# A change to a kernel

A Trainium2 kernel in raw Bass. Each change is traced through the code before it is run; then its result is given, and at the end why.

## The inputs

The reference program's inputs, by name, type and shape:

~~~text
x: float32 [8, 112, 512]
ctx_2048: float32 [8, 375, 512]
L0_attn_W_K: float32 [16, 128, 512]
L0_attn_W_Q: float32 [16, 128, 512]
L0_attn_W_V: float32 [16, 128, 512]
L0_attn_W_O: float32 [512, 2048]
L0_xattn_Wq: float32 [512, 512]
L0_xattn_Wk: float32 [512, 512]
L0_xattn_Wv: float32 [512, 512]
L0_ffn_gate_w: float32 [8, 512]
L0_ffn_expert_gate: float32 [8, 352, 512]
L0_ffn_expert_up: float32 [8, 352, 512]
L0_ffn_expert_down: float32 [8, 512, 352]
L0_ffn_shared_gate: float32 [704, 512]
L0_ffn_shared_up: float32 [704, 512]
L0_ffn_shared_down: float32 [512, 704]
~~~

## The kernel

This version passes the check below. Parts that the changes do not touch are left out, as marked.

~~~python
from contextlib import ExitStack
import concourse.bass as bass
from concourse import mybir
F32 = mybir.dt.float32
F32R = mybir.dt.float32r
U32 = mybir.dt.uint32
ALU = mybir.AluOpType
ACT = mybir.ActivationFunctionType
X = mybir.AxisListType.X
NB, T, D, NT = 8, 112, 512, 896
HT = NT // 2
KC = 4
NH, DH = 16, 128
M, MC, MS = 375, 3, 125
XH = 16
VW = 32
NE, NI = 8, 352
NS = 6
BS = 128
NBLK = (2 * NT + NE * (BS - 1)) // BS
NP, NO = 7, 7
NSL = NP + NO
RW = D + 2
# ... lines 24 to 26 left out
NA = 7
# ... lines 28 to 30 left out
LNE = 1e-5
# ... lines 32 to 38 stand in the diff
    def __init__(self, sem, keys, step):
        self.sem, self.keys, self.step, self.fired = sem, list(keys), step, 0
# ... lines 41 to 43 left out
    def did(self, key):
        assert self.keys[self.fired] == key, (key, self.keys[self.fired])
        self.fired += 1
        return self.sem, self.step
# ... lines 48 to 55 left out
class Once:
    def __init__(self, eng):
        self.eng, self.seen = eng, {}
    def wait_ge(self, sem, n):
# ... lines 60 to 66 stand in the diff
        place = [nc.sbuf_base + 63 & ~63]
        top = nc.sbuf_usable_end & ~31
        def over(name, shape, dt, offset):
            n = 4
            for d in shape[1:]:
                n *= d
            assert offset % 32 == 0 and offset + n <= top, (name, offset, n, top)
            return nc.alloc_sbuf_tensor_at(name, shape, dt, offset=offset)
# ... lines 75 to 83 left out
        def sig(name, keys, step=1):
            return Sig(stack.enter_context(nc.semaphore(name)), keys, step)
        def lane(name, keys):
            return sig("d_" + name, keys, 16)
        banks = [stack.enter_context(nc.psum_tensor(f"bank{i}", [128, 512], F32)) for i in range(8)]
        ident = sb("ident", [128, 128], F32)
# ... lines 90 to 97 left out
        zt = over("zt", [128, RW], F32, place[0])
        xn = [sb("xn0", [128, D], F32)]
        w01 = sb("w01", [T, 2, NB], F32)
        slot = sb("slot", [T, 2, NB], U32)
        eid = sb("eid", [1, NSL], U32)
        base = place[0]
        slots_d = nc.dram_tensor("slots", (NBLK * BS, RW), F32).ap()
        xa = sb("xa", [128, NA, D], F32)
        mask = sb("mask", [T, T], F32)
# ... lines 107 to 112 left out
        wqx = [over(f"wqx{i}", [128, KC, D], F32R, place_w + i * KC * D * 4) for i in range(2)]
        wv_f = sb("wv_f", [128, KC, 256], F32)
# ... lines 115 to 117 left out
        ctx_f = [over(f"ctx_f{i}", [128, KC, MS], F32, place_wo + i * 2048) for i in range(2)]
# ... lines 119 to 134 left out
        rs = [sb(f"rs{i}", [T, 4], F32) for i in range(2)]
# ... lines 136 to 143 stand in the diff
            o += 16 * HT
# ... lines 145 to 147 left out
        ctx = [pair(f"ctx{i}", [128, KC, MS]) for i in range(2)]
        start_p = place[0]
        wide = top - 32768
        assert start_p <= wide
        place[0] = wide
        wkv = pair("wkv", [128, KC, 2, D])
        room = {
            "xa": [base, base + NA * D * 4], "mask": [base + NA * D * 4, place_f],
            "wv": [place_w + 2 * KC * D * 4, place_wo], "wo": [place_w2, place_qk], "mid": [place_qk, place_z],
            "z": [place_z, place_z2], "free": [start_p, wide],
# ... lines 158 to 166 left out
        def pairl(name, shape, where):
            return sbl(name + "_hi", shape, F32R, where), sbl(name + "_lo", shape, F32R, where)
        sq = [sbl(f"sq{i}", [MS, 256], F32, "wv") for i in range(2)]
        kn = [sbl(f"kn{i}", [MS, 256], F32, "wv") for i in range(2)]
        vb = [sbl(f"vb{i}", [MS, XH, VW], F32, "wv" if i < 2 else "mid") for i in range(6)]
        assert room["wv"][0] == place_w + 2 * KC * D * 4 + 2 * XH * 64 * 4
        kT = [sbl(f"kT{i}", [128, 2, MS], F32, "mid") for i in range(6)]
        assert room["mid"][0] == place_v
        ctx += [pairl(f"ctx{i}", [128, KC, MS], "mid") for i in (2, 3)]
        assert room["mid"][0] <= place_v + NB * 256 * 4
        ee = [sbl(f"ee{i}", [MS, 4 * T], F32, "mid" if i < 6 else "z") for i in range(8)]
        qT = [sbl(f"qT{i}", [128, 2, 2, T], F32, "mid") for i in range(2)]
        oo = [sbl(f"oo{i}", [128, 4 * T], F32, w) for i, w in enumerate(("mid", "mask"))]
# ... lines 180 to 186 left out
        gw = pairl("gw", [128, KC, NE], "mid")
# ... lines 188 to 214 left out
        rows = [sb("rows0", [T, 4, RW], F32)]
# ... lines 216 to 231 left out
        tab = sb("tab", [T, 2 * T + NE * NE + NSL * NE + NE + NB], F32)
# ... lines 233 to 245 left out
        QK = [(n, j) for n in range(2) for j in range(2)]
        VB = (0, 2, 4, 6)
# ... lines 248 to 261 stand in the diff
        pj_uses = [("v", 0, 0), ("v", 0, 2)] + qk_uses(0) + [("v", 0, 4), ("v", 0, 6)]
# ... lines 263 to 272 left out
        keys = [(u, m) for u in range(NU) for m in range(MC)]
# ... lines 274 to 277 left out
        def aside(n):
            b, i = n // 6, n % 6
            if i in (0, 3):
                return ("o", n // MC - 1) if n else None
# ... lines 282 to 288 stand in the diff
            if n + 3 < NK:
# ... lines 290 to 300 left out
        its, unit_of, job_of, last_of = [], [], [], {}
# ... lines 302 to 320 left out
        for n, (kind, j, k, _) in enumerate(its):
# ... lines 322 to 345 left out
        down_end = {c: [d for d in downs if d[1] == c][-1] for c in range(NS)}
# ... lines 347 to 371 stand in the diff
            while r < T:
# ... lines 373 to 387 left out
        padded = lane("pad", [0])
        consts_set = sig("consts_set", ["eps1", "zt", "zn", "eps"] + [("one", i) for i in range(12)] + [("route", i) for i in range(NE + NRB + 2)])
# ... lines 390 to 392 left out
        scaled1 = sig("scaled1", range(len(FIRST)))
# ... lines 394 to 399 left out
        wv_hi, wv_lo, wv0_lo = sig("wv_hi", range(NH // 2)), sig("wv_lo", range(1, NH // 2)), sig("wv0_lo", [0])
        wo_hi, wo_lo = sig("wo_hi", range(NH // 2)), sig("wo_lo", range(NH // 2))
        pj_full = sig("pj_full", pj_uses)
        pj_dve = sig("pj_dve", [u for u in pj_uses if not by_act(u)])
# ... lines 404 to 410 left out
# ... lines 411 to 417 stand in the diff
# ... lines 418 to 434 left out
# ... lines 435 to 447 stand in the diff
# ... lines 448 to 451 left out
        pr, p2, eq, oh, oc, sc = m3("pr"), m3("p2"), m3("eq"), [m3("oh0"), m3("oh1")], m3("oc"), m3("sc")
# ... lines 453 to 458 left out
        cum = small["cum"][:, :].rearrange("p (b e) -> p b e", e=NE)
# ... lines 460 to 467 left out
        def tensor(e):
# ... lines 469 to 483 left out
            def qk_pe(h, n, j):
                u, p = ("qk", h, n, j), wqk[h % 2]
                w.wait_ge(*(wqk_lo if h > 1 else wqk0_lo)[h])
                w.wait_ge(*xT_done[1][3 * n + 3])
                pj_wait(u)
                for k in range(KC):
                    i = mm3(PJ[u][:, 0:HT], at(p, ALL, k, toks(j * 128, 128)), at(xT, ALL, k, toks(n * HT, HT)),
                            k == 0, k == KC - 1)
                i.then_inc(*pj_full.did(u))
# ... lines 493 to 511 left out
            def v_pe(p, groups=VB):
                w.wait_ge(*(wv_lo[p] if p else wv0_lo[0]))
                for b in groups:
# ... lines 515 to 522 stand in the diff
                                    at(wv, ALL, k, ALL), k == 0, k == KC - 1)
                    i.then_inc(*pj_full.did(u))
            def scores_pe(h):
# ... lines 526 to 553 left out
            def z_pe(h):
# ... lines 555 to 557 left out
                for g in range(2):
# ... lines 559 to 561 left out
                    for c in range(4):
                        i = e.matmul(PJ[u][:, c * T:(c + 1) * T], vv[h // 2 % 2][:, 4 * g + c, o:o + 128],
# ... lines 564 to 573 stand in the diff
                    i.then_inc(*pj_full.did(u))
# ... lines 575 to 578 left out
            def turn_first(i):
                w.wait_ge(*(xn_act if i < 5 else xn_dve)[i])
                if i > 3:
                    w.wait_ge(*xT_done[1][i - 4])
                turn_rows(banks[(6, 7, 4, 5)[i % 4]], xn_f[i], 128).then_inc(*turned1.did(i))
# ... lines 584 to 598 stand in the diff
            qk_pe(0, 0, 1)
# ... lines 600 to 603 left out
            for h in range(NH - 1):
                pair_o = 0 < h < 14 and h % 2 == 0
                if h + 1 in SEVEN:
# ... lines 607 to 612 left out
# ... lines 613 to 629 stand in the diff
# ... lines 630 to 667 left out
            def rows_turn(it):
                n, u = at_item[it], ("t", it)
                w.wait_ge(*kn_done[it])
                tx_free(tx_before[u])
                for g in range(2):
                    i = e.transpose(TX[u][:, g * MS:(g + 1) * MS], kn[n % 2][0:MS, g * 128:(g + 1) * 128], ident[0:MS, 0:MS])
                i.then_inc(*tx_full.did(u))
# ... lines 675 to 899 left out
# ... lines 900 to 912 stand in the diff
            o_pe(last, (6,))
# ... lines 914 to 929 left out
# ... lines 930 to 938 stand in the diff
            e.matmul(GU["R"][0:T, 0:64], tab[:, T:2 * T], small["cum"][:, 0:64], start=False, stop=True)
            e.matmul(GU["R"][0:T, 64:72], tab[:, T:2 * T], small["cum"][:, 64:72], start=True, stop=True).then_inc(*gu_full.did("R"))
# ... lines 941 to 949 left out
        def scalar(e):
            w, own = Once(e), chain["act"]
            def hi(out, src):
                return e.activation(out, src, ACT.Copy)
# ... lines 954 to 959 left out
            def norm_root(which, j, R):
                w.wait_ge(*mv_done[which][j])
                w.wait_ge(*consts_set["eps1"])
                root(which, j, R, mv[0:R, j, 1:2], rstd[0:R, j:j + 1], epsc[0:R, 1:2]).then_inc(*root_done[which].did(j))
# ... lines 964 to 983 left out
            def qk_act(h, halves=range(2)):
                if h > 1:
                    w.wait_ge(*scored[h - 2, 1])
                for n in halves:
                    u = ("qk", h, n, 1)
                    w.wait_ge(*pj_full[u])
                    hi(qk[h % 2][:, 1, toks(n * HT, HT)], PJ[u][:, 0:HT]).then_inc(*pj_act.did(u))
# ... lines 991 to 1020 left out
            def pt_copy(h):
                w.wait_ge(*p_turned[h, 1])
                if h:
                    w.wait_ge(*pj_full["z", h - 1, 1])
                hi(pt[1][:, :], banks[7][0:T, 0:4 * T]).then_inc(*pt_act.did(h))
            def z_act(h):
                if h > 1:
                    w.wait_ge(*pj_full["o", h // 2 - 1, NA - 1])
                for g in range(2):
                    u = ("z", h, g)
# ... lines 1031 to 1047 stand in the diff
                w.wait_ge(*consts_set["eps1"])
                root(1, g, 128, mv[:, a:b, 1], rstd[:, a:b], epsc[:, 1:2]).then_inc(*root_done[1].did(g))
# ... lines 1050 to 1053 left out
            def first_hi(i):
                w.wait_ge(*turned1[i])
                norm_hi(1, i, 128, banks[(6, 7, 4, 5)[i % 4]])
# ... lines 1057 to 1061 left out
            wv_hi_act(0)
# ... lines 1063 to 1073 stand in the diff
                first_hi(i)
# ... lines 1075 to 1084 left out
            for h in range(NH - 1):
# ... lines 1086 to 1110 left out
                elif h == 13:
# ... lines 1112 to 1115 left out
                    pt_copy(h)
# ... lines 1117 to 1130 stand in the diff
                    exp_act(h + 1, (1,))
            def rows_square(u, m):
                n = at_item[u, m]
                R = T if m == "q" else MS
# ... lines 1135 to 1145 left out
            def rows_root(u, m):
                n = at_item[u, m]
                R = T if m == "q" else MS
# ... lines 1149 to 1166 left out
            def norm_hi_x(which, b):
                w.wait_ge(*tx_full["n", which, b])
                norm_hi(which, b, T, TX["n", which, b])
# ... lines 1170 to 1253 left out
            def part_hi(k, p):
                for n, a, b in piece(k):
                    if n == p:
                        w.wait_ge(*(Fd_in if p == 3 else Fu_in)[k % 2][k])
                        if k == 1:
# ... lines 1259 to 1271 stand in the diff
                w.wait_ge(*t_full["x", j])
# ... lines 1273 to 1313 left out
            def wqx_hi_act(k):
                w.wait_ge(*wqx_in[0])
                w.wait_ge(*pj_full["qk", NH - 1, 1, 1])
                hi(wqx[0][:, 2 * k:2 * k + 2, :], wqx_f[:, 2 * k:2 * k + 2, :]).then_inc(*wqx_hi.did(k))
# ... lines 1318 to 1324 stand in the diff
            rows_root(*keys[1])
# ... lines 1326 to 1341 stand in the diff
                step(n)
                if n == 0:
                    w.wait_ge(*gw_in[0])
# ... lines 1345 to 1375 left out
        def vector(e):
            w, own = Once(e), chain["dve"]
            def low(out, src, high):
                return e.tensor_tensor(out, src, high.bitcast(F32), ALU.subtract)
# ... lines 1380 to 1401 left out
            def qk_dve(h, halves=range(2)):
                if h > 1:
                    w.wait_ge(*scored[h - 2, 1])
                for n in halves:
                    u = ("qk", h, n, 0)
                    w.wait_ge(*pj_full[u])
                    e.tensor_copy(qk[h % 2][:, 0, toks(n * HT, HT)], PJ[u][:, 0:HT]).then_inc(*pj_dve.did(u))
# ... lines 1409 to 1478 left out
            def pt_copy(h):
                w.wait_ge(*p_turned[h, 0])
                if h:
                    w.wait_ge(*pj_full["z", h - 1, 1])
                e.tensor_copy(pt[0][:, :], banks[6][0:T, 0:4 * T]).then_inc(*pt_dve.did(h))
            def z_low(h):
                for g in range(2):
                    u, z = ("z", h, g), (ALL, h % 2, toks(g * HT, HT))
                    w.wait_ge(*z_hi[h, g])
                    low(zT[1].__getitem__(z), PJ[u][:, 0:HT], zT[0].__getitem__(z)).then_inc(*pj_dve.did(u))
            def o_add(p, tiles):
                for j in tiles:
                    u = ("o", p, j)
                    w.wait_ge(*pj_full[u])
                    if p:
                        w.wait_ge(*pj_dve["o", p - 1, j])
                    e.tensor_tensor(xa[:, j, :], xa[:, j, :], PJ[u][:, :], ALU.add).then_inc(*pj_dve.did(u))
            def first_stats(i):
                w.wait_ge(*x_in[i][0])
                stats(1, i, 128, xa[:, i, :])
# ... lines 1499 to 1509 left out
            def wqk_low(h):
                w.wait_ge(*wqk_hi[h])
                low(wqk[h][1][:, :, :], wqk_f[h][:, :, :], wqk[h][0][:, :, :]).then_inc(*wqk0_lo.did(h))
# ... lines 1513 to 1536 stand in the diff
            qk_dve(0, (0,))
# ... lines 1538 to 1561 left out
            for h in range(NH - 1):
                pair_o = 0 < h < 14 and h % 2 == 0
                if h + 1 in SEVEN:
                    first_sum(h + 1)
                    if pair_o:
# ... lines 1567 to 1573 stand in the diff
                    o_add(h // 2 - 1, range(3, NA))
# ... lines 1575 to 1588 stand in the diff
# ... lines 1589 to 1595 left out
            def rows_sum(u, m):
                n = at_item[u, m]
                R = T if m == "q" else MS
                w.wait_ge(*squared[(u, m), "sq"])
                e.tensor_reduce(ss[n % 2][0:R, :], sq[n % 2][0:R, :].rearrange("p (h d) -> p h d", d=16), X, ALU.add).then_inc(
                    *summed.did((u, m)))
            def rows_finish(u, m, between=()):
                n = at_item[u, m]
                R = T if m == "q" else MS
# ... lines 1605 to 1623 left out
            def k_copy(u, m):
                n = keys.index((u, m))
                w.wait_ge(*tx_full["t", (u, m)])
                if n > 5:
                    w.wait_ge(*scored_x[n - 6, 3])
                e.tensor_copy(kT[n % 6][:, :, :], TX["t", (u, m)][:, 0:2 * MS].rearrange("p (g t) -> p g t", g=2)).then_inc(
                    *k_copied.did((u, m)))
# ... lines 1631 to 1733 left out
            def part_low(k, p):
                for n, a, b in piece(k):
                    if n == p:
                        w.wait_ge(*e_hi[k, p])
                        low(E[k % 2][1][:, a:b], F[k % 2][:, a:b], E[k % 2][0][:, a:b]).then_inc(*e_lo.did((k, p)))
            def turned_low(j):
                w.wait_ge(*xg_hi[j])
                low(xgT[j % 2][1][:, :, :], TB["x", j][:, :].rearrange("p (k t) -> p k t", k=KC), xgT[j % 2][0][:, :, :]).then_inc(
                    *xg_lo.did(j))
            def ht_low_dve(j):
# ... lines 1744 to 1750 stand in the diff
                    if j > 3:
                        w.wait_ge(*added[j % 4][j - 4])
                    e.tensor_scalar(yg[j % 4][:, :], YB[kind, j][:, :], meta[:, unit_of[j], 1:2], None, ALU.mult).then_inc(
                        *y_done.did((kind, j)))
# ... lines 1755 to 1766 stand in the diff
                    for i in splits(n, 0):
# ... lines 1768 to 1781 left out
                    for i in splits(n, 1):
# ... lines 1783 to 1795 stand in the diff
# ... lines 1796 to 1803 left out
            def wqx_low(k):
                w.wait_ge(*wqx_hi[k])
                z = slice(2 * k, 2 * k + 2)
                low(wqx[1][:, z, :], wqx_f[:, z, :], wqx[0][:, z, :]).then_inc(*wqx_lo.did(k))
# ... lines 1808 to 1819 left out
            z_low(NH - 1)
# ... lines 1821 to 1841 stand in the diff
# ... lines 1842 to 1883 left out
            do(e.tensor_tensor(eq, p2, each(v8("m2")), ALU.is_equal))
# ... lines 1885 to 1892 stand in the diff
                e.tensor_tensor(to[:, n:, :], src[:, n:, :], src[:, 0:NB - n, :], ALU.add).then_inc(*own.step())
                e.tensor_copy(to[:, 0:n, :], src[:, 0:n, :]).then_inc(*own.step())
                w.wait_ge(*own.last())
# ... lines 1896 to 1902 stand in the diff
# ... lines 1903 to 1905 left out
            do(e.tensor_tensor(w01[:, 1, :], v8("m2"), v8("f"), ALU.mult))
# ... lines 1907 to 1914 stand in the diff
# ... lines 1915 to 1985 left out
        def gpsimd(e):
            w, own = Once(e), chain["pool"]
            def low(out, src, high):
                return e.tensor_tensor(out, src, high.bitcast(F32), ALU.subtract)
# ... lines 1990 to 1998 left out
            def ws_low(h):
                w.wait_ge(*ws_hi[h])
# ... lines 2001 to 2014 stand in the diff
            e.iota(zt[:, 0:1].bitcast(mybir.dt.int32), [[0, 1]], base=NT, channel_multiplier=1).then_inc(*consts_set.did("zn"))
            for h in range(NH - 1):
# ... lines 2017 to 2028 left out
                if h == 13:
# ... lines 2030 to 2050 stand in the diff
                if n == 0:
# ... lines 2052 to 2056 left out
            for i in range(NE + NRB):
                e.memset(consts[:, i:i + 1], float(NE - i if i < NE else (i - NE) * BS)).then_inc(*consts_set.did(("route", i)))
# ... lines 2059 to 2067 stand in the diff
                        w.wait_ge(*scattered[0][i][4 * i + 3])
                        e.tensor_copy(rows[i][:, :, 1:2], w01[:, 1, 4 * i:4 * i + 4].unsqueeze(2)).then_inc(*weighed1.did(i))
# ... lines 2070 to 2090 left out
        def sync(e):
# ... lines 2092 to 2104 left out
            def v_move(p, k):
                w.wait_ge(*pj_dve["v", p, 4 * k])
                w.wait_ge(*pj_act["v", p, 4 * k + 2])
                if p > 1:
                    w.wait_ge(*pj_full["z", 2 * p - 3, 1])
# ... lines 2110 to 2128 stand in the diff
            wqk_load(1)
            e.dma_start(mask[:, :], mask_d).then_inc(*mask_in.did(0))
# ... lines 2131 to 2135 left out
            for h in range(1, NH - 1):
# ... lines 2137 to 2166 stand in the diff
                for b in range(NB):
# ... lines 2168 to 2257 left out
def kernel(x, ctx_2048, L0_attn_W_K, L0_attn_W_Q, L0_attn_W_V, L0_attn_W_O, L0_xattn_Wq, L0_xattn_Wk, L0_xattn_Wv,
# ... lines 2259 to 2263 left out
    def c(a):
        return np.ascontiguousarray(a)
# ... lines 2266 to 2274 left out
    ctx = inner(np.asarray(ctx_2048).reshape(NB, MC, MS, D))
    wcat = np.concatenate([np.asarray(L0_xattn_Wk), np.asarray(L0_xattn_Wv)], axis=0)
    wcat = wcat.reshape(2, XH, 16, 2, D).transpose(0, 3, 1, 2, 4).reshape(2 * 512, D)
    wkv = inner(wcat).reshape(128, KC * 1024)
    wqx = inner(L0_xattn_Wq).reshape(128, KC * D)
    gw = inner(L0_ffn_gate_w)
# ... lines 2281 to 2284 left out
    moe = np.zeros((NS, 128, SC), np.float32)
# ... lines 2286 to 2292 left out
    wexp = np.concatenate([eup.reshape(NE, 128, KC * 2 * NI), edn], axis=2)
# ... lines 2294 to 2296 left out
    number = np.arange(T)[:, None] + T * np.arange(NB)[None, :]
    cst = np.concatenate([np.triu(np.ones((T, T)), 1), np.tile(row, (T, 1)), number], axis=1).astype(np.float32)
# ... lines 2299 to 2305 stand in the diff
    nc = bacc.Bacc("TRN2", target_bir_lowering=False, num_devices=1)
# ... lines 2307 to 2311 left out
~~~

## The check

Each version is built for the chip and then run in the instruction-level simulator with its race detector on. The run must end, and the outputs must be finite and agree with the reference within bounds. A version can fail by a data race, a semaphore race, a deadlock, NaN or inf, wrong values, a read of memory that it has not written, or a refusal by the build. The simulator fills memory that was never written with NaN and refuses most reads of bytes that still belong to an earlier tile.

## Change 1, to the kernel above

~~~diff
--- before.py
+++ after.py
@@ -32,7 +32,7 @@
 SC = KC * 256 + D
 LAST = 2 * D
 NRB = -(-NT // BS)
-FIRST = ((0, 1), (1, 4), (4, NA))
+FIRST = ((0, 1), (1, 3), (3, 4), (4, NA))
 SEVEN = range(2, 14)
 ORDER = (1, 2, 6, 7, 5, 4, 3)
 class Sig:
@@ -60,7 +60,7 @@
         if self.seen.get(id(sem), 0) < n:
             self.seen[id(sem)] = n
             self.eng.wait_ge(sem, n)
-def decoder_layer(nc, x_d, ctx_d, wqk_d, wv_d, wo_d, wqx_d, wkv_d, gw_d, moe_d, wexp_d, ident_d, mask_d, cst_d,
+def decoder_layer(nc, x_d, ctx_d, wqk_d, wv_d, wo_d, wqx_d, wkv_d, gw_d, moe_d, wexp_d, mask_d, cst_d,
                   out_d):
     stack = ExitStack()
     with stack:
@@ -136,8 +136,11 @@
         rc = [sb(f"rc{i}", [T, 4], F32) for i in range(2)]
         end_a = place[0]
         ws = [over(f"ws{n}", [128, KC, 256], F32R, end_a + i * KC * 1024) for i, n in enumerate(("hi", "lo"))]
+        wkv_f3 = over("wkv_f3", [128, KC, 256], F32, end_a)
+        ctx_f23 = [over(f"ctx_f{i}", [128, KC, MS], F32, end_a + KC * 1024 + (i - 2) * 2048) for i in (2, 3)]
         o = end_a + 2 * KC * 1024
         tx, tx_f, part = [], [], []
+        diff = over("diff", [128, 128], mybir.dt.int32, o)
         for i in range(4):
             tx_f.append([over(f"tx_f{i}{n}", [128, 2, HT], F32, o + k * 8 * HT) for k, n in enumerate("ab")])
             tx.append([over(f"tx{i}{n}", [128, 2, HT], F32R, o + k * 8 * HT) for k, n in enumerate(("hi", "lo"))])
@@ -248,14 +251,14 @@
         def qk_uses(h):
             return [("p", h, i) for i in ORDER] if h in SEVEN else [("qk", h, n, j) for n, j in QK]
         def during(h):
-            q = qk_uses(h + 1)
+            q = qk_uses(h + 1)[h == 14:]
             if h % 2:
                 return q + [("v", (h + 1) // 2, b) for b in (4, 6)]
             o = [("o", h // 2 - 1, j) for j in range(NA)] if 0 < h < 14 else []
             return q[:2] + o[:3] + q[2:] + o[3:]
         def behind(h):
             if h == 13:
-                return [("o", 6, j) for j in range(NA)]
+                return qk_uses(NH - 1)[:1] + [("o", 6, j) for j in range(NA)]
             return [("v", h // 2 + 1, b) for b in (0, 2)] if h % 2 == 0 and h < 14 else []
         def by_act(u):
             return (u[0] == "p" and u[2] == 1) or (u[0] == "qk" and u[3] == 1) or (u[0] == "v" and u[2] % 4 == 2)
@@ -282,7 +285,7 @@
             if i == 1:
                 return ("n", 2, b + 1) if b + 1 < NB else None
             return (("n", 3, b - 1) if i == 2 else ("g", b - 1, i + 1)) if b else None
-        tx_uses = [("t", keys[0]), ("t", keys[1]), ("n", 2, 0), ("t", keys[2])]
+        tx_uses = [("t", keys[0]), ("t", keys[1]), ("t", keys[2]), ("n", 2, 0)]
         for n in range(NK):
             if aside(n):
                 tx_uses += [aside(n)]
@@ -347,25 +350,29 @@
         def splits(n, when):
             kind, j, k, second = its[n]
             if kind == "s":
-                return {(0, 2): [(1, 0), (1, 3)], (1, 2): [(2, 0), (2, 3)], (1, 1): [(3, 0)], (2, 0): [(3, 2)], (2, 2): [(3, 1)]}.get((k, when), [])
+                return {(0, 2): [(1, 0), (1, 3)], (1, 2): [(2, 0), (2, 3)], (1, 1): [(3, 0)], (2, 0): [(3, 2)], (2, 2): [(3, 1)], (2, 1): [(4, 2)]}.get((k, when), [])
             if when == 2:
                 return []
             if k == NJ - 1:
                 return [] if when else [(k, 3)] if second else [(k - 1, 3)]
             if second:
-                return ([(k, 3)] if k > 3 else [(4, 2)], [(k + 1, 3)])[when]
+                return ([(k, 3)] if k > 3 else [(4, 1)], [(k + 1, 3)])[when]
             if k == 3:
-                return [(3, 3), (4, 0), (4, 1)] if when else []
+                return [(3, 3)] if when else [(4, 0)]
             return ([(k + 1, 0), (k + 1, 1)], [(k + 1, 2)])[when]
         KP = [(0, p[0]) for p in piece(0)] + [i for n in range(len(its)) for w_ in (0, 2, 1) for i in splits(n, w_)]
         JE = range(NBLK)
         chain = {n: Chain(stack.enter_context(nc.semaphore("own_" + n))) for n in ("act", "dve", "pool")}
         x_in = [lane(f"x{j}", [0]) for j in range(NA)]
-        id_in, mask_in = lane("ident", [0]), lane("mask", [0])
+        mask_in = lane("mask", [0])
+        diff_set, ident_set = sig("diff_set", [0]), sig("ident_set", [0])
         wqk_in = [lane(f"wqk{i}", range(i, NH, 2)) for i in range(2)]
         wv_in, wo_in = lane("wv", range(NH // 2)), lane("wo", range(NH // 2))
-        wkv_in, wqx_in, gw_in, clear = lane("wkv", range(KC)), lane("wqx", [0]), lane("gw", [0]), lane("clear", [0])
-        ctx_in = [lane(f"ctx{i}", range(i, NB * MC, 2)) for i in range(2)]
+        wkv_in, wqx_in, gw_in, clear = lane("wkv", range(KC - 1)), lane("wqx", [0]), lane("gw", [0]), lane("clear", range(3))
+        ctx_lane = [lane(f"ctx{i}", [n for n in range(i, NB * MC, 2) if n not in (2, 3)]) for i in range(2)]
+        ahead_in = lane("ahead", ("wkv", 2, 3))
+        ctx_in = [ahead_in if n in (2, 3) else ctx_lane[n % 2] for n in range(NB * MC)]
+        ctx_from = [ctx_f23[n - 2] if n in (2, 3) else ctx_f[n % 2] for n in range(NB * MC)]
         row_parts = {}
         for b in range(NB):
             r, row_parts[b] = 0, []
@@ -411,7 +418,7 @@
         wkv_hi, wkv_lo = sig("wkv_hi", range(KC)), sig("wkv_lo", range(KC))
         wqx_hi, wqx_lo = sig("wqx_hi", range(2)), sig("wqx_lo", range(2))
         gw_hi, gw_lo = sig("gw_hi", [0]), sig("gw_lo", [0])
-        ctx_hi, ctx_lo = sig("ctx_hi", range(NB * MC)), sig("ctx_lo", range(NB * MC))
+        ctx_hi, ctx_lo = sig("ctx_hi", [2, 3, 0, 1, *range(4, NB * MC)]), sig("ctx_lo", range(NB * MC))
         kb_full, summed, rooted = (sig(n, items) for n in ("kb_full", "summed", "rooted"))
         squared = sig("squared", [(it, p) for it in items for p in ("sq", "v") if it[1] != "q" or p == "sq"])
         kn_done, tx_full, q_turned = sig("kn_done", items), sig("tx_full", tx_uses), sig("q_turned", range(NU))
@@ -435,13 +442,13 @@
         h_hi, h_lo = sig("h_hi", h_order), sig("h_lo", h_order)
         ac_full = sig("ac_full", downs)
         xs_first = sig("xs_first", range(4))
-        probs_in, probs_done, oc_done, cum_done = (sig(n, [0]) for n in ("probs_in", "probs_exp", "oc_done", "cum_done"))
+        probs_in, probs_done, counted = sig("probs_in", [0]), sig("probs_exp", [0]), sig("counted", ["oc", "cum"])
         slot_done, eid_done, rows_n = sig("slot_done", [0]), sig("eid_done", [0]), sig("rows_n", range(NB))
         e_hi = sig("e_hi", KP)
         e_lo = sig("e_lo", KP)
         t_full, xg_hi, xg_lo = sig("t_full", t_uses), sig("xg_hi", JE), sig("xg_lo", JE)
         ht_hi, ht_lo, y_full, y_done = sig("ht_hi", JE), sig("ht_lo", JE), sig("y_full", y_uses), sig("y_done", y_uses)
-        numbered, weighed = sig("numbered", range(2)), sig("weighed", [(0, 0), (0, 1)])
+        labelled = sig("labelled", [(x, i) for i in range(2) for x in ("number", "weight")])
         weighed1 = sig("weighed1", range(2))
         def m3(name):
             return small[name][:, 0:64].rearrange("p (b e) -> p b e", e=NE)
@@ -515,8 +522,8 @@
                     u = ("v", p, b)
                     pj_wait(u)
                     for c in range(min(2, NA - b)):
-                        if p == 0 and b == 0 and c:
-                            turn_first(2)
+                        if p == 0 and b + c in (1, 2):
+                            turn_first(b + c + 1)
                         w.wait_ge(*xT_done[1][b + c])
                         for k in range(KC):
                             i = mm3(PJ[u][:, c * 256:c * 256 + 256], at(xT, ALL, k, toks((b + c) * 128, 128)),
@@ -564,10 +571,10 @@
                                      pt[g][:, c * T:(c + 1) * T], start=True, stop=True)
                     i.then_inc(*pj_full.did(u))
             def o_pe(p, tiles):
-                w.wait_ge(*pj_dve["z", 2 * p + 1, 1])
                 w.wait_ge(*wo_lo[p])
                 for j in tiles:
                     u = ("o", p, j)
+                    w.wait_ge(*pj_dve["z", 2 * p + 1, 0 if (j + 1) * 128 <= HT else 1])
                     pj_wait(u)
                     for c in range(2):
                         i = mm3(PJ[u][:, :], at(zT, ALL, c, toks(j * 128, 128)), at(wo, ALL, c, ALL), c == 0, c == 1)
@@ -584,15 +591,12 @@
             def warm(n):
                 for _ in range(n):
                     e.transpose(banks[3][:, 0:128], ident[:, :], ident[:, :])
-            w.wait_ge(*id_in[0])
-            warm(14)
+            w.wait_ge(*ident_set[0])
+            warm(24)
             turn_first(0)
-            warm(34)
+            warm(24)
             turn_first(1)
-            warm(4)
-            v_pe(0, (0,))
-            turn_first(3)
-            v_pe(0, (2,))
+            v_pe(0, (0, 2))
             qk_pe(0, 0, 0)
             for i in range(4, NA):
                 turn_first(i)
@@ -613,17 +617,15 @@
                     if pair_o:
                         o_pe(h // 2 - 1, range(3, NA))
                 else:
-                    for n, j in QK:
+                    for n, j in QK[h == 14:]:
                         qk_pe(h + 1, n, j)
                 if h % 2:
                     v_pe((h + 1) // 2, (4, 6))
                 turn_p(h)
+                scores_pe(h + 1)
+                z_pe(h)
                 if h == 13:
-                    z_pe(h)
-                scores_pe(h + 1)
-                if h != 13:
-                    z_pe(h)
-                if h == 13:
+                    qk_pe(NH - 1, *QK[0])
                     o_pe(6, range(NA))
                 elif h % 2 == 0 and h < 14:
                     v_pe(h // 2 + 1, (0, 2))
@@ -900,13 +902,14 @@
             rows_pe(*keys[2])
             z_pe(NH - 1)
             rows_turn(keys[0])
+            o_pe(last, (0,))
             rows_pe(*keys[3])
-            o_pe(last, (0,))
             rows_turn(keys[1])
-            o_pe(last, (1, 2))
+            o_pe(last, (1,))
+            rows_turn(keys[2])
+            o_pe(last, (2,))
             norm_turn(2, 0)
             o_pe(last, (3,))
-            rows_turn(keys[2])
             rows_pe(0, "q")
             o_pe(last, (4, 5))
             queries_turn(0)
@@ -930,9 +933,9 @@
             up_pe(0, 3, 0)
             up_pe(0, 3, 1)
             down_pe(2, (0, 3))
-            w.wait_ge(*oc_done[0])
+            w.wait_ge(*counted["oc"])
             w.wait_ge(*tab_in[1])
-            w.wait_ge(*cum_done[0])
+            w.wait_ge(*counted["cum"])
             w.wait_ge(*consts_set["route", NE + NRB])
             gu_wait("R")
             e.matmul(GU["R"][0:T, 0:64], tab[:, 0:T], small["oc"][:, :], start=True, stop=False)
@@ -1031,17 +1034,18 @@
                     w.wait_ge(*pj_full[u])
                     hi(zT[0][:, h % 2, toks(g * HT, HT)], PJ[u][:, 0:HT]).then_inc(*z_hi.did((h, g)))
             def wkv_hi_act(k):
-                w.wait_ge(*wkv_in[k])
+                w.wait_ge(*(ahead_in[3] if k == 3 else wkv_in[k]))
+                f = wkv_f3 if k == 3 else wv_f
                 w.wait_ge(*pj_full["p", SEVEN[-1], 3])
                 w.wait_ge(*pj_dve["p", SEVEN[-1], 3])
-                hi(wkv[0][:, k, :, :], wv_f[:, :, :].rearrange("p (a b) n -> p a (b n)", a=2)).then_inc(*wkv_hi.did(k))
+                hi(wkv[0][:, k, :, :], f[:, :, :].rearrange("p (a b) n -> p a (b n)", a=2)).then_inc(*wkv_hi.did(k))
             def ctx_hi_act(n):
-                w.wait_ge(*ctx_in[n % 2][n])
+                w.wait_ge(*ctx_in[n][3 if n == 2 else n])
                 if n > 3:
                     w.wait_ge(*kb_full[2 * ((n - 4) // MC) + 1, (n - 4) % MC])
                 elif n > 1:
                     w.wait_ge(*pj_full["z", NH - 3, 1])
-                hi(ctx[n % 4][0][:, :, :], ctx_f[n % 2][:, :, :]).then_inc(*ctx_hi.did(n))
+                hi(ctx[n % 4][0][:, :, :], ctx_from[n][:, :, :]).then_inc(*ctx_hi.did(n))
             def first_root(g):
                 a, b = FIRST[g]
                 w.wait_ge(*mv_done[1][b - 1])
@@ -1063,11 +1067,12 @@
             first_rows(1)
             first_rows(2)
             first_hi(1)
+            first_root(2)
+            first_hi(2)
             first_rows(3)
             wqk_hi_act(0)
-            first_hi(2)
             first_hi(3)
-            first_root(2)
+            first_root(3)
             first_rows(4)
             v_act(0, (2,))
             for i in range(4, NA):
@@ -1117,14 +1122,16 @@
                     z_act(h)
                     exp_act(h + 1)
                     wkv_hi_act(1)
+                    wkv_hi_act(2)
                     wo_hi_act(7)
-                    wkv_hi_act(2)
+                    wkv_hi_act(3)
                 else:
                     qk_act(h + 1, (0,))
+                    ctx_hi_act(2)
+                    ctx_hi_act(3)
+                    qk_act(h + 1, (1,))
+                    pt_copy(h)
                     ctx_hi_act(0)
-                    qk_act(h + 1, (1,))
-                    wkv_hi_act(3)
-                    pt_copy(h)
                     ctx_hi_act(1)
                     exp_act(h + 1, (0,))
                     z_act(h)
@@ -1259,13 +1266,13 @@
                             w.wait_ge(*ac_full[0, NS - 1, 3])
                         if k > 1:
                             kind, j = jobs[k - 2]
-                            if kind == "s" and k == 3 and p in (0, 2):
+                            if kind == "s" and (k == 3 and p in (0, 2) or k == 4 and p == 0):
                                 w.wait_ge(*gu_full["u", 1, 2 * j, 1])
-                            elif kind == "s":
+                            elif kind == "s" and (k, p) != (4, 2):
                                 w.wait_ge(*y_full[kind, j, 3])
-                            elif p == 3:
+                            elif kind != "s" and p == 3:
                                 w.wait_ge(*y_full["e", last_of[k - 2]])
-                            else:
+                            elif kind != "s":
                                 w.wait_ge(*gu_full["b", last_of[k - 2], 1])
                         hi(E[k % 2][0][:, a:b], F[k % 2][:, a:b]).then_inc(*e_hi.did((k, p)))
             def turned_hi(j):
@@ -1318,7 +1325,6 @@
             w.wait_ge(*pj_full["v", NH // 2 - 1, 6])
             w.wait_ge(*wkv_lo[KC - 1])
             rows_square(*keys[0])
-            ctx_hi_act(2)
             rows_root(*keys[0])
             rows_square(*keys[1])
             pt_copy(NH - 1)
@@ -1326,16 +1332,15 @@
             wqx_hi_act(0)
             w.wait_ge(*scored[NH - 1, 1])
             rows_square(*keys[2])
-            ctx_hi_act(3)
             z_act(NH - 1)
             rows_root(*keys[2])
             wqx_hi_act(1)
+            norm_root(2, 0, T)
             w.wait_ge(*pj_full["z", NH - 1, 1])
             w.wait_ge(*pj_dve["z", NH - 1, 1])
             rows_square(*keys[3])
+            norm_hi_x(2, 0)
             rows_root(*keys[3])
-            norm_root(2, 0, T)
-            norm_hi_x(2, 0)
             rows_square(0, "q")
             rows_root(0, "q")
             for n in range(NK):
@@ -1513,24 +1518,28 @@
             def first_low(i):
                 norm_low(1, i, 128, banks[(6, 7, 4, 5)[i % 4]])
             def first_rows(i):
-                w.wait_ge(*scaled1[2])
+                w.wait_ge(*scaled1[len(FIRST) - 1])
                 e.tensor_scalar(xn_f[i][:, :], xa[:, i, :], mv[:, i, 0:1], rstd[:, i:i + 1], ALU.subtract, ALU.mult).then_inc(*xn_dve.did(i))
+            w.wait_ge(*diff_set[0])
+            e.tensor_scalar(ident[:, :], diff[:, :], 0.0, None, ALU.is_equal).then_inc(*ident_set.did(0))
             first_stats(0)
             first_scale(0)
-            for i in range(1, 4):
-                first_stats(i)
+            first_stats(1)
+            first_stats(2)
             first_low(0)
             first_scale(1)
             w.wait_ge(*wv_hi[0])
             low(wv[1][:, :, :], wv_f[:, :, :], wv[0][:, :, :]).then_inc(*wv0_lo.did(0))
+            first_stats(3)
+            first_low(1)
+            first_scale(2)
+            first_low(2)
             first_stats(4)
-            first_low(1)
             first_stats(5)
-            first_low(2)
+            first_low(3)
             wqk_low(0)
-            first_low(3)
             first_stats(6)
-            first_scale(2)
+            first_scale(3)
             first_rows(5)
             first_rows(6)
             v_dve(0, (0,))
@@ -1567,7 +1576,7 @@
                         o_add(h // 2 - 1, range(3))
                     sums(h + 1)
                 else:
-                    qk_dve(h + 1)
+                    qk_dve(h + 1, range(h == 14, 2))
                 if h and h + 2 in SEVEN:
                     ws_sum(h + 2)
                 if pair_o:
@@ -1575,14 +1584,12 @@
                 if h % 2:
                     v_dve((h + 1) // 2, (4,))
                 pt_copy(h)
-                if h == 13:
-                    z_low(h)
                 shift(h + 1)
-                if h != 13:
-                    z_low(h)
+                z_low(h)
                 if h == 0:
                     ws_sum(2)
                 if h == 13:
+                    qk_dve(NH - 1, (0,))
                     o_add(6, range(NA))
                 elif h % 2 == 0 and h < 14:
                     v_dve(h // 2 + 1, (0,))
@@ -1744,7 +1751,7 @@
                 w.wait_ge(*ht_hi[j])
                 low(hT[j % 2][1][:, :, :], TB["h", j][:, 0:3 * BS].rearrange("p (k t) -> p k t", k=3), hT[j % 2][0][:, :, :]).then_inc(
                     *ht_lo.did(j))
-            def y_out(kind, j):
+            def y_out(kind, j, between=()):
                 if kind == "e":
                     w.wait_ge(*y_full[kind, j])
                     w.wait_ge(*meta_in[0])
@@ -1755,12 +1762,15 @@
                     return
                 for t in range(4):
                     u = (kind, j, t)
+                    if t == 2:
+                        for i in between:
+                            part_low(*i)
                     w.wait_ge(*y_full[u])
                     if j:
                         w.wait_ge(*y_done[kind, j - 1, t])
                     e.tensor_tensor(xs[:, 4 + t, :], xs[:, 4 + t, :], YB[u][0:T, :], ALU.add).then_inc(*y_done.did(u))
             def job_dve(n):
-                kind, j, k, _ = its[n]
+                kind, j, k, second = its[n]
                 prev = its[n - 1] if n else (None, 0)
                 nxt = its[n + 1] if n + 1 < len(its) else (None, 0)
                 if kind == "s":
@@ -1783,13 +1793,17 @@
                         part_low(*i)
                     return
                 if prev[0] == "s":
-                    y_out(*prev[0:2])
-                for i in splits(n, 0):
-                    part_low(*i)
+                    y_out(*prev[0:2], splits(n, 0))
+                if k > 3:
+                    for i in splits(n, 0):
+                        part_low(*i)
                 if prev[0] == "e":
                     ht_low_dve(prev[1])
                 if nxt[0] == "e":
                     turned_low(nxt[1])
+                if k == 3 and second:
+                    for i in splits(n, 0):
+                        part_low(*i)
                 if j > 1:
                     w.wait_ge(*t_full["h", j - 2])
                 u = ("b", j, 1)
@@ -1821,21 +1835,20 @@
             w.wait_ge(*pj_full["z", NH - 1, 1])
             k_copy(*keys[0])
             rows_finish(*keys[2])
-            wqx_low(1)
-            rows_sum(*keys[3])
             o_add(last, (0,))
             w.wait_ge(*pj_dve["o", last, 0])
             stats(2, 0, T, xa[0:T, 0, :])
             k_copy(*keys[1])
-            w.wait_ge(*clear[0])
+            w.wait_ge(*clear[2])
             w.wait_ge(*padded[0])
             norm_rows(2, 0, T, xa[0:T, 0, :], xn[0])
-            rows_finish(*keys[3])
+            k_copy(*keys[2])
+            wqx_low(1)
+            rows_sum(*keys[3])
             o_add(last, (1,))
             norm_low_x(2, 0)
-            o_add(last, (2,))
-            k_copy(*keys[2])
-            o_add(last, (3,))
+            rows_finish(*keys[3])
+            o_add(last, (2, 3))
             rows_sum(0, "q")
             rows_finish(0, "q")
             o_add(last, (4, 5))
@@ -1885,8 +1898,8 @@
             do(e.tensor_tensor(eq, eq, rev, ALU.mult))
             do(e.tensor_reduce(v8("f"), eq, X, ALU.max))
             do(e.tensor_tensor(oh[1], each(v8("f")), rev, ALU.is_equal))
-            e.tensor_tensor(oc, oh[0], oh[1], ALU.add).then_inc(*oc_done.did(0))
-            w.wait_ge(*oc_done[0])
+            e.tensor_tensor(oc, oh[0], oh[1], ALU.add).then_inc(*counted.did("oc"))
+            w.wait_ge(*counted["oc"])
             w.wait_ge(*consts_set["route", NE + NRB + 1])
             src = oc
             for n, to in ((1, eq), (2, sc)):
@@ -1896,7 +1909,7 @@
                 src = to
             e.tensor_tensor(cum[:, 5:, :], src[:, 4:, :], src[:, 0:NB - 4, :], ALU.add).then_inc(*own.step())
             w.wait_ge(*own.last())
-            e.tensor_copy(cum[:, 1:5, :], src[:, 0:4, :]).then_inc(*cum_done.did(0))
+            e.tensor_copy(cum[:, 1:5, :], src[:, 0:4, :]).then_inc(*counted.did("cum"))
             up_low(0, 2)
             s_low(4, 2)
             up_mul(0, 3)
@@ -1907,8 +1920,8 @@
             w.wait_ge(*tab_in[1])
             for i in range(2):
                 o = 2 * T + NE * NE + NSL * NE + NE + 4 * i
-                e.tensor_copy(rows[i][:, :, 0:1].bitcast(U32), tab[:, o:o + 4].unsqueeze(2)).then_inc(*numbered.did(i))
-                e.tensor_copy(rows[i][:, :, 1:2], w01[:, 0, 4 * i:4 * i + 4].unsqueeze(2)).then_inc(*weighed.did((0, i)))
+                e.tensor_copy(rows[i][:, :, 0:1].bitcast(U32), tab[:, o:o + 4].unsqueeze(2)).then_inc(*labelled.did(("number", i)))
+                e.tensor_copy(rows[i][:, :, 1:2], w01[:, 0, 4 * i:4 * i + 4].unsqueeze(2)).then_inc(*labelled.did(("weight", i)))
             w.wait_ge(*gu_full["R"])
             w.wait_ge(*tab_in[1])
             cnt = GU["R"][0:T, 64:72]
@@ -2001,14 +2014,16 @@
                 low(ws[1][:, :, :], wqk_f[h % 2][:, :, :], ws[0][:, :, :]).then_inc(*ws_lo.did(h))
             def wkv_low(k):
                 w.wait_ge(*wkv_hi[k])
-                low(wkv[1][:, k, :, :], wv_f[:, :, :].rearrange("p (a b) n -> p a (b n)", a=2), wkv[0][:, k, :, :]).then_inc(
+                f = wkv_f3 if k == 3 else wv_f
+                low(wkv[1][:, k, :, :], f[:, :, :].rearrange("p (a b) n -> p a (b n)", a=2), wkv[0][:, k, :, :]).then_inc(
                     *wkv_lo.did(k))
             def ctx_low(n):
                 w.wait_ge(*ctx_hi[n])
-                low(ctx[n % 4][1][:, :, :], ctx_f[n % 2][:, :, :], ctx[n % 4][0][:, :, :]).then_inc(*ctx_lo.did(n))
+                low(ctx[n % 4][1][:, :, :], ctx_from[n][:, :, :], ctx[n % 4][0][:, :, :]).then_inc(*ctx_lo.did(n))
             def ones(i):
                 e.memset(vb[i][:, :, 16:17], 1.0).then_inc(*consts_set.did(("one", 2 * i)))
                 e.memset(vb[i][:, :, 17:VW], 0.0).then_inc(*consts_set.did(("one", 2 * i + 1)))
+            e.iota(diff[:, :], [[1, 128]], base=0, channel_multiplier=-1).then_inc(*diff_set.did(0))
             e.memset(epsc[:, 1:2], LNE).then_inc(*consts_set.did("eps1"))
             e.memset(zt[:, :], 0.0).then_inc(*consts_set.did("zt"))
             w.wait_ge(*consts_set["zt"])
@@ -2030,21 +2045,21 @@
                     wkv_low(0)
                     wkv_low(1)
                 if h == 14:
+                    wkv_low(3)
                     w.wait_ge(*pj_full["v", NH // 2 - 1, 6])
                     e.memset(epsc[:, 0:1], 1e-6).then_inc(*consts_set.did("eps"))
                     ones(0)
                     ones(1)
                     ctx_low(0)
-                    wkv_low(3)
                     ctx_low(1)
                 if h == 13:
+                    wkv_low(2)
                     wo_low(7)
-                    wkv_low(2)
             ctx_low(2)
+            ctx_low(3)
             w.wait_ge(*scored[NH - 1, 1])
             for i in range(2, 6):
                 ones(i)
-            ctx_low(3)
             for n in range(NK):
                 for k in ctx_step.get(n, []):
                     ctx_low(k)
@@ -2059,9 +2074,8 @@
             e.memset(tab[:, T:2 * T], 1.0).then_inc(*consts_set.did(("route", NE + NRB)))
             e.memset(small["cum"][:, 0:NE], 0.0).then_inc(*consts_set.did(("route", NE + NRB + 1)))
             w.wait_ge(*slot_done[0])
-            w.wait_ge(*clear[0])
-            w.wait_ge(*numbered[1])
-            w.wait_ge(*weighed[0, 1])
+            w.wait_ge(*clear[2])
+            w.wait_ge(*labelled["weight", 1])
             for k in range(2):
                 for i in range(2):
                     if k:
@@ -2110,19 +2124,25 @@
                 for i, (b, r, j, z, n) in enumerate(moves[k]):
                     e.dma_start(vv[p % 2][r:r + n, b, :], vt[z:z + n, j, :]).then_inc(*v_moved[k].did((p, i)))
             def wkv_load(k):
-                w.wait_ge(*(wkv_lo[k - 1] if k else wv_lo[NH // 2 - 1]))
-                e.dma_start(wv_f[:, :, :].rearrange("p a n -> p (a n)"), wkv_d[:, k * 1024:(k + 1) * 1024]).then_inc(
-                    *wkv_in.did(k))
+                if k == 3:
+                    w.wait_ge(*pj_full["p", SEVEN[-1], 3])
+                else:
+                    w.wait_ge(*(wkv_lo[k - 1] if k else wv_lo[NH // 2 - 1]))
+                e.dma_start((wkv_f3 if k == 3 else wv_f)[:, :, :].rearrange("p a n -> p (a n)"), wkv_d[:, k * 1024:(k + 1) * 1024]).then_inc(
+                    *(ahead_in.did("wkv") if k == 3 else wkv_in.did(k)))
             def ctx_load(n):
-                w.wait_ge(*(ctx_lo[n - 2] if n > 1 else wo_lo[NH // 2 - 1]))
-                e.dma_start(ctx_f[n % 2][:, :, :], ctx_d[n // MC, n % MC]).then_inc(*ctx_in[n % 2].did(n))
+                if n in (2, 3):
+                    w.wait_ge(*pj_full["p", SEVEN[-1], 3])
+                else:
+                    w.wait_ge(*(ctx_lo[n - 2] if n > 1 else wo_lo[NH // 2 - 1]))
+                e.dma_start(ctx_from[n][:, :, :], ctx_d[n // MC, n % MC]).then_inc(*ctx_in[n].did(n))
             def x_load(j):
                 e.dma_start(xa[:, j, :], x_d[j]).then_inc(*x_in[j].did(0))
             x_load(0)
-            e.dma_start(ident[:, :], ident_d).then_inc(*id_in.did(0))
-            for j in range(1, 4):
-                x_load(j)
+            x_load(1)
+            x_load(2)
             wv_load(0)
+            x_load(3)
             wqk_load(0)
             for j in range(4, NA):
                 x_load(j)
@@ -2137,30 +2157,31 @@
                 if h % 2:
                     wqk_load(h + 2)
                     v_move((h + 1) // 2, 0)
-                if h == 5:
-                    w.wait_ge(*consts_set["zn"])
-                    e.dma_start(slots_d.rearrange("(u p) d -> p u d", p=128),
-                                zt[:, :].unsqueeze(1).to_broadcast([128, NBLK, RW])).then_inc(*clear.did(0))
-                    e.dma_start(out_d[NT:, :], zt[:, 2:]).then_inc(*padded.did(0))
                 if h == 13:
                     wkv_load(0)
                     wkv_load(1)
-                if h == 14:
-                    wkv_load(3)
-                    ctx_load(2)
-                    ctx_load(3)
                 if h % 2:
                     wo_load(h // 2 + 1)
                     if h + 3 < NH:
                         wqk_load(h + 3)
                         wv_load((h + 1) // 2 + 1)
                         v_move((h + 1) // 2, 1)
+                if h in (3, 5, 7):
+                    z = slice((h - 3) // 2 * 7, (h - 3) // 2 * 7 + 7)
+                    w.wait_ge(*consts_set["zn"])
+                    e.dma_start(slots_d.rearrange("(u p) d -> p u d", p=128)[:, z, :],
+                                zt[:, :].unsqueeze(1).to_broadcast([128, 7, RW])).then_inc(*clear.did((h - 3) // 2))
+                if h == 9:
+                    e.dma_start(out_d[NT:, :], zt[:, 2:]).then_inc(*padded.did(0))
                 if h == 13:
                     w.wait_ge(*wqk_lo[NH - 2])
                     w.wait_ge(*wqk_lo[NH - 1])
                     e.dma_start(wqx_f[:, :, :].rearrange("p a n -> p (a n)"), wqx_d).then_inc(*wqx_in.did(0))
                     wkv_load(2)
                     v_move(NH // 2 - 1, 1)
+                    wkv_load(3)
+                    ctx_load(2)
+                    ctx_load(3)
                     ctx_load(0)
                     ctx_load(1)
             def rows_load(tiles):
@@ -2299,7 +2320,7 @@
     i = np.arange(T)
     arrays = {
         "x": c(x).reshape(7, 128, D), "ctx": c(ctx), "wqk": c(wqk), "wv": c(wvp), "wo": c(wo), "wqx": c(wqx), "wkv": c(wkv), "gw": c(gw),
-        "moe": c(moe), "wexp": c(wexp), "ident": np.eye(128, dtype=np.float32),
+        "moe": c(moe), "wexp": c(wexp),
         "mask": np.where(i[:, None] >= i[None, :], 0.0, -1e10).astype(np.float32),
         "cst": c(cst),
     }
~~~

### Trace

1. The diff, in order.
   - FIRST gains a group: (1,3), (3,4).
   - `ident` is built on chip from `diff` and the `ident_d` input goes.
   - `wkv_f3` and `ctx_f23` are placed over `ws` at `end_a`.
   - The projection of `("qk",15,0,0)` moves from h=14 to the end of h=13.
   - `tx_uses` swaps two entries. `splits` moves pieces (4,0), (4,1) and (4,2).
   - Lanes `ahead_in` and `ctx_lane` are new, and `clear` now has 3 keys. `ctx_hi` is reordered to 2,3,0,1. `counted` and `labelled` merge signals.
   - On PE the first turns move, `o_pe` waits per tile, and `z_pe`/`scores_pe` are reordered.
   - ACT, DVE, Pool and sync orders follow. The zero DMA becomes three parts at h=3,5,7, with the pad at h=9.

2. Ident. Pool runs `e.iota(diff..., [[1,128]], base=0, channel_multiplier=-1)`, giving j-p. DVE waits `diff_set[0]` and writes `is_equal` 0.0. The values lie within ±127, exact in fp32. PE waits `ident_set[0]` before `warm(24)`. `diff` starts at end_a+8192, in the `tx_f` area, which first serves head 2. This closes.

3. FIRST groups. `first_scale(2)` follows `first_stats(3)`. ACT runs `first_hi(1)`, `first_root(2)`, `first_hi(2)`, `first_rows(3)`. PE does tile 0, `turn_first(2)`, tile 1, `turn_first(3)`, tile 2. Turn 2 needs `first_rows(2)`, issued before `first_hi(1)`. Turn 3 needs `first_rows(3)`, which follows `first_hi(2)` and so needs turn 2, already issued. There is no cycle. DVE's late `first_rows` now waits group 3, `len(FIRST)-1`. The body of ACT's `first_rows` is left out.

4. Lane `ahead_in`. Keys are "wkv",2,3, sixteen each. All readers wait for key 3, or 48: `ahead_in[3]` in `wkv_hi_act(3)`, and `[3 if n == 2 else n]` for the two contexts. The Trainium skill's DMA page says that DMAs in flight on one semaphore can fill each other's count, so only the full total is sound. 48 is the full total.

5. The move of `("qk",15,0,0)`. `during(14)` drops the first use, and `behind(13)` starts with it. PE: `QK[h == 14:]` gives three, and `qk_pe(NH - 1, *QK[0])` comes before `o_pe(6,...)`. DVE: `qk_dve(NH - 1, (0,))` before `o_add`, then `range(True, 2)`, which is n=1. ACT keeps both halves of j=1. The target qk[1] was read by scores of 13, and `scored[13,1]` is waited. The three lists agree.

6. `o_pe` waits. For j=0,1,2, (j+1)*128 is 128, 256, 384, all at most 448, so half 0 is enough. For j=3, 512 exceeds 448 and half 1 is waited. This matches the token range of `toks(j * 128, 128)`.

7. Clearing. NBLK=(1792+1016)//128=21, which is three slices of 7. Every former `clear[0]` reader waits `clear[2]`, 48, the total. The pad DMA at h=9 reads `zt`, and `norm_rows` into xn[0] waits `clear[2]` and `padded[0]`. Closed.

8. TX order at the tail. PE: t0, t1, t2, then n2. DVE: `k_copy` 0, 1, `norm_rows`, `k_copy` 2, `norm_low_x`. `norm_turn(2,0)` follows `rows_turn(keys[2])`, which needs `rows_finish(keys[2])`, issued early on DVE. `o_add(last,(0,))` needs `o_pe(last,(0,))`, issued after `rows_turn(keys[0])`. No cycle shows.

9. Expert pieces. For k=3 after a shared job, `y_out(..., splits(n, 0))` runs (4,0) before t=2. The `k > 3` branch does not repeat it. With `second`, (4,1) runs once after `turned_low`. (4,2) goes at s, k=2, when=1. Each piece keeps one place in KP. `e_hi` for (4,0) waits a `gu_full` that precedes the down matmuls, so t=2 is not held in a circle.

10. The staging over `ws`. Each ws tile is 4*256*4=4096 bytes. `wkv_f3` covers end_a+0..4096, `ctx_f2` +4096..6096, `ctx_f3` +6144..8144. The loads wait `pj_full["p",13,3]`, the last in ORDER, so ws is dead by then. What else lives there? `ctx = [pair(...) for i in range(2)]` allocates from `place[0]`, whose last printed value is `end_a`; lines 145 to 147 are left out. If the allocator had been moved past the tx area, `start_p` would be above end_a+8192+4*16*448=end_a+36864. Then `assert start_p <= wide` with wkv of 32768 bytes at the top would leave wkv clear of tx. Yet `wkv_hi_act` waits for `("p",13,3)` on both PE and DVE, which suggests that wkv does lie over tx. That puts the two ctx pairs below, most likely from end_a, four tiles of 2000 bytes: ctx0 about +0..4032, ctx1 about +4032..8048.

11. Test that against readers. ACT at h=14: `ctx_hi_act(2)`, `ctx_hi_act(3)`, the second qk half, `pt_copy`, `ctx_hi_act(0)`, `ctx_hi_act(1)`. `ctx_hi_act(0)` waits only for its own load, and writes ctx[0] hi, +0..2000, inside `wkv_f3`. Pool's `wkv_low(3)` reads `wkv_f3`, and ACT has no wait on `wkv_lo[3]` there. Is a wait hidden in `ctx_load(0)`? That waits `wo_lo[7]`, which Pool raises in h=13, before `wkv_low(3)`. So nothing orders the two.

12. The same for the contexts. Pool issues `ctx_low(0)`, `ctx_low(1)` at h=14 and `ctx_low(2)`, `ctx_low(3)` only after the loop. `ctx_hi_act(1)` writes ctx[1] hi at about +4032..6032, over `ctx_f2` at +4096. `ctx_low(2)` reads `ctx_from[2]` later and would get other bytes. Before the change, ctx 2 and 3 came from `ctx_f0` and `ctx_f1`, outside this area, so this hazard is new.

13. Weighing. Steps 2 to 9 close. The staging in ws is the riskiest access. Its overlap with ctx[0] and ctx[1] rests on omitted allocator lines, but the assert and the wkv waits point to it. If so, ACT's write of ctx[0] against Pool's read of `wkv_f3` is unordered and is met first, as a data race, ahead of the wrong low parts. If the omitted lines set ctx above ws, the version should pass. The forecast is a data race, held with moderate confidence.

Verdict before the run: it fails with a data race (chance of passing: 46 in 100).

### Result

The version failed with a data race.

~~~text
RaceCondition: Single-core race (core 0)
WRITE(ctx0_hi_135) without proper synchronization with prior op READ(wkv_f3_112) which is Pool instruction #54, but this WRITE is only synchronized with Pool instructions through #53.
Prior Instruction I-1206 :  PL TensorTensor wait:S[wkv_hi]>=4 out=[dt.float32r@wkv_lo_140_set+3072:[[4096, 128], [1, 1024]]] in=[dt.float32@wkv_f3_112_set:[[1024, 128], [1, 1024]], dt.float32@wkv_hi_139_set+3072:[[4096, 128], [1, 1024]]] op=AluOpType.subtract  update:S[wkv_lo]++1
Current Instruction I-1963 : ACT Activation wait:S[d_ctx0]>=16 out=[dt.float32r@ctx0_hi_135_set:[[500, 128], [1, 500]]] in=[dt.float32@ctx_f0_80_set:[[500, 128], [1, 500]], 0, 1, 0] func=ActivationFunctionType.Copy  update:S[ctx_hi]++1
~~~

## Trying a fix

Steps 10 and 11 found this fault. ACT's I-1963 writes `ctx0_hi` while Pool's I-1206, #54, reads `wkv_f3`, and ACT is synchronized only through #53. A repair needs waits for the staging's readers, with `ctx_low(2)` and `ctx_low(3)` moved ahead of contexts 0 and 1.

~~~diff
--- before.py
+++ after.py
@@ -419,5 +419,5 @@
         wqx_hi, wqx_lo = sig("wqx_hi", range(2)), sig("wqx_lo", range(2))
         gw_hi, gw_lo = sig("gw_hi", [0]), sig("gw_lo", [0])
-        ctx_hi, ctx_lo = sig("ctx_hi", [2, 3, 0, 1, *range(4, NB * MC)]), sig("ctx_lo", range(NB * MC))
+        ctx_hi, ctx_lo = (sig(n, [2, 3, 0, 1, *range(4, NB * MC)]) for n in ("ctx_hi", "ctx_lo"))
         kb_full, summed, rooted = (sig(n, items) for n in ("kb_full", "summed", "rooted"))
         squared = sig("squared", [(it, p) for it in items for p in ("sq", "v") if it[1] != "q" or p == "sq"])
@@ -1046,4 +1046,7 @@
                 elif n > 1:
                     w.wait_ge(*pj_full["z", NH - 3, 1])
+                else:
+                    w.wait_ge(*wkv_lo[KC - 1])
+                    w.wait_ge(*ctx_lo[3])
                 hi(ctx[n % 4][0][:, :, :], ctx_from[n][:, :, :]).then_inc(*ctx_hi.did(n))
             def first_root(g):
@@ -2051,4 +2054,6 @@
                     ones(0)
                     ones(1)
+                    ctx_low(2)
+                    ctx_low(3)
                     ctx_low(0)
                     ctx_low(1)
@@ -2056,6 +2061,4 @@
                     wkv_low(2)
                     wo_low(7)
-            ctx_low(2)
-            ctx_low(3)
             w.wait_ge(*scored[NH - 1, 1])
             for i in range(2, 6):
@@ -2135,5 +2138,5 @@
                     w.wait_ge(*pj_full["p", SEVEN[-1], 3])
                 else:
-                    w.wait_ge(*(ctx_lo[n - 2] if n > 1 else wo_lo[NH // 2 - 1]))
+                    w.wait_ge(*(ctx_lo[n - 2 if n > 5 else n - 4] if n > 1 else wo_lo[NH // 2 - 1]))
                 e.dma_start(ctx_from[n][:, :, :], ctx_d[n // MC, n % MC]).then_inc(*ctx_in[n].did(n))
             def x_load(j):
~~~

ACT now writes contexts 0 and 1 only after Pool has read `wkv_f3` and both early contexts. Pool's low writes follow `ctx_hi`, so they are covered too. With the new key order, loads 4 and 5 wait for keys 0 and 1, counts 3 and 4 as before. Pool needs nothing that ACT issues after the new waits, so no cycle is seen. Left-out uses of `ctx_lo` and tiles at `start_p` remain the risk; passing is likelier than not. Chance of passing: 77 in 100.

The patched version passed the check.

The run confirms that the patched version builds, ends and agrees with the reference; it was not run on a chip. The patch cures the fault and keeps the staging over `ws`. It gives up overlap: ACT waits for `ctx_low(3)` already before context 0, likely more order than that write needs. No run tested a hunk alone, so the need for the reordered lows and the changed load waits is not proven separately.

## Why change 1 failed

The rule comes from the message, and the Trainium skill's architecture page agrees: engines are independent, and unsynchronised access to the same memory is a real hazard. Before the change the k=3 weights were staged in `wv_f`, and contexts 2 and 3 in `ctx_f0` and `ctx_f1`, so ACT's first writes of contexts 0 and 1 met no staging that Pool had yet to read. A chip could be harmed too, since a late Pool read would take context data as weights; not run.

The trace in hindsight. The forecast was right. Steps 10 and 11 decided it: `wkv_f3` under ctx0, and `ctx_load(0)` ordered only behind `wo_lo[7]`. Recounted: 4*256*4 = 4096, 8192 + 4*16*448 = 36864, (1792 + 1016)//128 = 21.

Step 10 inferred the place of ctx from the `wkv_hi_act` waits, with allocator lines left out; the message settles that ctx0 hi and `wkv_f3` overlap, though not the exact offset. Step 12's second fault, `ctx_low(2)` reading `ctx_f2` after ctx1 is written, is likely, but no run showed it alone; the patched version closes it by ordering both early lows before ACT writes contexts 0 and 1. Step 3 left the body of ACT's `first_rows` open.

To carry over. When a staging buffer is placed over a dead tile, list every later tile allocated on those bytes, and check that its writes are ordered, by a wait, a chain of waits or, on the reading engine itself, an explicit drain, after every read of the staging bytes that they cover. Here the read left unordered was a Pool subtract one instruction past the wait that was inherited.
